# A change to a kernel

A Trainium2 kernel in raw Bass. Each change is traced through the code before it is run; then its result is given, and at the end why.

## The inputs

From the reference program:

~~~python
kernel_name = 'mk_gnn_ffn_d4_gnn_r8_9f68f3'
~~~

The reference program's inputs, by name, type and shape:

~~~text
x: float32 [2500, 256]
src: int32 [80000]
dst: int32 [80000]
L0_gnn_W_l: float32 [256, 256]
L0_gnn_W_r: float32 [256, 256]
L0_gnn_b_r: float32 [256]
L0_ffn_Wr: float32 [256, 8]
L0_ffn_br: float32 [8]
L0_ffn_W1: float32 [8, 256, 512]
L0_ffn_b1: float32 [8, 512]
L0_ffn_W2: float32 [8, 512, 256]
L0_ffn_b2: float32 [8, 256]
L0_ffn_gamma: float32 [256]
L0_ffn_beta: float32 [256]
L1_gnn_W: float32 [256, 256]
L1_gnn_b: float32 [256]
L1_gnn_gamma: float32 [256]
L1_gnn_beta: float32 [256]
L1_ffn_router_w1: float32 [256, 128]
L1_ffn_router_b1: float32 [128]
L1_ffn_router_w2: float32 [128, 6]
L1_ffn_router_b2: float32 [6]
L1_ffn_expert_w1: float32 [6, 256, 256]
L1_ffn_expert_b1: float32 [6, 256]
L1_ffn_expert_w2: float32 [6, 256, 256]
L1_ffn_expert_b2: float32 [6, 256]
L1_ffn_expert_w3: float32 [6, 256, 256]
L1_ffn_expert_b3: float32 [6, 256]
L2_gnn_W1: float32 [256, 1024]
L2_gnn_b1: float32 [1024]
L2_gnn_W2: float32 [1024, 256]
L2_gnn_b2: float32 [256]
L2_ffn_gamma: float32 [256]
L2_ffn_beta: float32 [256]
L2_ffn_Wr: float32 [256, 8]
L2_ffn_br: float32 [8]
L2_ffn_W1: float32 [8, 256, 512]
L2_ffn_b1: float32 [8, 512]
L2_ffn_W2: float32 [8, 512, 256]
L2_ffn_b2: float32 [8, 256]
L3_gnn_W: float32 [256, 64]
L3_gnn_Wl: float32 [4, 64]
L3_gnn_Wr: float32 [4, 64]
L3_gnn_b: float32 [64]
L3_ffn_Wr: float32 [256, 8]
L3_ffn_br: float32 [8]
L3_ffn_W1: float32 [8, 256, 256]
L3_ffn_b1: float32 [8, 256]
L3_ffn_g1: float32 [8, 256]
L3_ffn_be1: float32 [8, 256]
L3_ffn_m1: float32 [8, 256]
L3_ffn_v1: float32 [8, 256]
L3_ffn_W2: float32 [8, 256, 256]
L3_ffn_b2: float32 [8, 256]
L3_ffn_g2: float32 [8, 256]
L3_ffn_be2: float32 [8, 256]
L3_ffn_m2: float32 [8, 256]
L3_ffn_v2: float32 [8, 256]
L3_ffn_Wo: float32 [8, 256, 256]
L3_ffn_bo: float32 [8, 256]
~~~

## The kernel

This version passes the check below. Parts that the changes do not touch are left out, as marked.

~~~python
from contextlib import ExitStack
import concourse.bass as bass
from concourse import mybir
F32 = mybir.dt.float32
F16 = mybir.dt.float16
I32 = mybir.dt.int32
ALU = mybir.AluOpType
ACT = mybir.ActivationFunctionType
AX = mybir.AxisListType
P = 128
N = 2500
D = 256
DK = D // P
NT = -(-N // P)
NP = NT * P
BLK = 512
NB = NP // BLK
TB = BLK // P
E = 80000
GC = 5
# ... lines 21 to 26 stand in the diff
ds = bass.ds
class Steps:
    def __init__(self, eng, sem, base=0):
        self.eng, self.sem, self.n = eng, sem, base
    def step(self, ins):
        ins.then_inc(self.sem, 1)
        self.n = self.n + 1
    def join(self, ins):
        self.step(ins)
        self.eng.wait_ge(self.sem, self.n)
# ... lines 37 to 42 left out
def phase_setup(nc, m, x, src, dst):
    sem = nc.alloc_semaphore
    main_in, tail_in, edges_in = sem("main_in"), sem("tail_in"), sem("edges_in")
    tail_zeroed, made, dve_own = sem("tail_zeroed"), sem("consts_made"), sem("setup_dve")
    turned, turned_rng, turned_row = sem("edges_turned"), sem("range_turned"), sem("range_row")
    full = N // P
    with (
        nc.sbuf_tensor("edge_i", [P, 2, GC * P], I32) as edge_i,
        nc.sbuf_tensor("edge_f", [P, 2, GC * P], F32) as edge_f,
        nc.sbuf_tensor("bounds", [P, 2, NT], F32) as bounds,
        nc.sbuf_tensor("tile_low", [P, 2], F32) as tile_low,
        nc.sbuf_tensor("group_no", [P, 2, NG], F32) as group_no,
        nc.sbuf_tensor("bounds_row", [P, 2, NG], F32) as bounds_row,
        nc.sbuf_tensor("touch", [P, 3, NG], F32) as touch,
        nc.sbuf_tensor("ends", [P, 4], F32) as ends,
        nc.psum_tensor("turn_ps", [P, 4, 4, P], F32) as ps,
        nc.Block() as block,
    ):
        @block.sync
        def _(sp):
            sp.dma_start(edge_i[0:NG, 0, :], src.rearrange("(p e) -> p e", p=NG)).then_inc(edges_in, 16)
            sp.dma_start(edge_i[0:NG, 1, :], dst.rearrange("(p e) -> p e", p=NG)).then_inc(edges_in, 16)
            sp.dma_start(m.x[:, 0:full, :], x[0:full * P, :].rearrange("(t p) d -> p t d", p=P)).then_inc(main_in, 16)
            sp.wait_ge(tail_zeroed, 1)
            sp.dma_start(m.x[0:N - full * P, full, :], x[full * P:N, :]).then_inc(tail_in, 16)
            sp.wait_ge(main_in, 16)
            sp.wait_ge(tail_in, 16)
        @block.gpsimd
        def _(pool):
            own = Steps(pool, made)
            pool.memset(m.x[:, full, :], 0.0).then_inc(tail_zeroed, 1)
            own.step(pool.memset(m.ones[:, :], 1.0))
# ... lines 75 to 80 stand in the diff
                               allow_small_or_imprecise_dtypes=True))
            own.step(pool.iota(m.part_no[:, :], pattern=[[0, 1]], base=0, channel_multiplier=1,
                               allow_small_or_imprecise_dtypes=True))
            own.step(pool.iota(tile_low[:, 0:1], pattern=[[0, 1]], base=0, channel_multiplier=P,
                               allow_small_or_imprecise_dtypes=True))
            own.step(pool.iota(tile_low[:, 1:2], pattern=[[0, 1]], base=P, channel_multiplier=P,
                               allow_small_or_imprecise_dtypes=True))
# ... lines 88 to 92 left out
        def _(dve):
            own = Steps(dve, dve_own)
            dve.wait_ge(edges_in, 32)
            dve.memset(m.zeros16[:, :], 0.0)
# ... lines 97 to 121 left out
        def _(pe):
            pe.wait_ge(made, 3)
            pe.wait_ge(dve_own, 2)
            for i in range(2):
                for k in range(GC):
                    n = i * GC + k
                    pe.transpose(ps[:, n // 4, n % 4, 0:NG], edge_f[0:NG, i, k * P:(k + 1) * P],
                                 m.ident[0:NG, 0:NG]).then_inc(turned, 1)
            pe.wait_ge(dve_own, 5)
            for i in range(2):
                pe.transpose(ps[0:NT, 3, i, 0:NG], bounds[0:NG, i, :], m.ident[0:NG, 0:NG]).then_inc(turned_rng, 1)
            pe.wait_ge(dve_own, 15 + 10)
            for i in range(2):
                pe.transpose(ps[0:1, 3, 2 + i, 0:NT], ends[0:NT, 2 + i:3 + i], m.ident[0:NT, 0:NT]).then_inc(turned_row, 1)
def phase_counts(nc, m):
# ... lines 137 to 148 stand in the diff
    ):
        dst_no = m.src_no[:, HALF:HALF + P]
        @block.vector
        def _(dve):
            used = dve.alloc_register("groups_built")
            dve.reg_mov(used, 0)
            with dve.Fori(0, NT) as t:
                first = dve.value_load(m.ranges[0:1, 0, ds(t, 1)], min_val=0, max_val=NG - 1)
                last = dve.value_load(m.ranges[0:1, 1, ds(t, 1)], min_val=1, max_val=NG)
                with dve.Fori(first, last) as g:
                    n = dve.snap(used)
                    for j in range(GC):
                        dve.wait_ge(slot_free, n * GC + (j + 1))
                        dve.tensor_scalar(hot_dst[:, j, :], dst_no, m.dst_col[:, ds(g * GC + j, 1)], None, ALU.is_equal)
                        dve.tensor_scalar(hot_src[:, j, :], m.src_no[:, :], m.src_col[:, ds(g * GC + j, 1)], None,
                                          ALU.is_equal).then_inc(built, 1)
                    dve.reg_add(used, used, 1)
                dve.wait_ge(built, dve.snap(used) * GC)
                dve.tensor_scalar(m.dst_col[:, :], m.dst_col[:, :], -float(P), None, ALU.add).then_inc(moved, 1)
                dve.wait_ge(moved, t + 1)
        @block.tensor
        def _(pe):
# ... lines 171 to 184 stand in the diff
                        for b in range(NB):
                            mm = pe.matmul(acc[:, b, :], hot_dst[:, j, :], hot_src[:, j, b * BLK:(b + 1) * BLK],
                                           start=False, stop=False, skip_group_check=True)
# ... lines 188 to 226 stand in the diff
    own.join(dve.tensor_tensor(var, st[:, :, 2], st[:, :, 5], ALU.add))
    own.step(dve.tensor_scalar(mean, mean, 0.5, None, ALU.mult))
    own.step(dve.tensor_scalar(var, var, 1.0 / D, EPS, ALU.mult, ALU.add))
    own.join(dve.tensor_tensor(tmp, tmp, tmp, ALU.mult))
    own.join(dve.scalar_tensor_tensor(var, tmp, 0.25, var, ALU.mult, ALU.add))
def phase_norm(nc, m, name, src, out, outT=None, gamma=None, beta=None, scale=None, finish=None):
    sem = nc.alloc_semaphore
    dve_own, want_root, root, ready = (sem(f"{name}_{s}") for s in ("dve", "want_root", "root", "ready"))
    turned, turned_out, affine_in = (sem(f"{name}_{s}") for s in ("turned", "turned_out", "affine_in"))
    with (
        nc.sbuf_tensor(f"{name}_st", [P, NT, 6], F32) as st,
        nc.sbuf_tensor(f"{name}_mean", [P, NT], F32) as mean,
        nc.sbuf_tensor(f"{name}_var", [P, NT], F32) as var,
        nc.sbuf_tensor(f"{name}_tmp", [P, NT], F32) as tmp,
        nc.sbuf_tensor(f"{name}_gb", [P, 2, D], F32) as gb,
        nc.psum_tensor(f"{name}_ps", [P, 4, TB, P], F32) as ps,
        nc.Block() as block,
    ):
        @block.sync
        def _(sp):
            if gamma is not None:
                sp.dma_start(gb[:, 0, :], gamma.partition_broadcast(P)).then_inc(affine_in, 16)
                sp.dma_start(gb[:, 1, :], beta.partition_broadcast(P)).then_inc(affine_in, 16)
        @block.vector
        def _(dve):
            own = Steps(dve, dve_own)
            with dve.Fori(0, NT) as t:
                dve.bn_stats(st[:, ds(t, 1), :].rearrange("p a s -> p (a s)"),
                             src[:, ds(t, 1), :].rearrange("p a d -> p (a d)")).then_inc(dve_own, 1)
            own.n = NT
            dve.wait_ge(dve_own, NT)
            stats_steps(own, dve, st, mean[:, :], var[:, :], tmp[:, :])
            dve.tensor_copy(var[:, :], var[:, :]).then_inc(want_root, 1)
            dve.wait_ge(root, 1)
# ... lines 261 to 263 left out
            for t in range(NT):
                if t:
                    pass
                if gamma is None:
                    dve.tensor_scalar(out[:, t, :], src[:, t, :], mean[:, t:t + 1], tmp[:, t:t + 1],
                                      ALU.subtract, ALU.mult).then_inc(ready, 1)
# ... lines 270 to 273 left out
                last = dve.tensor_tensor(out[:, t, :], out[:, t, :], gb[:, 1, :], ALU.add)
                if finish:
                    own.join(last)
                    if finish == "relu_add":
                        last = dve.scalar_tensor_tensor(m.x[:, t, :], out[:, t, :], 0.0, m.x[:, t, :], ALU.max, ALU.add)
                    else:
                        last = dve.tensor_tensor(m.x[:, t, :], out[:, t, :], m.x[:, t, :], ALU.add)
                last.then_inc(ready, 1)
# ... lines 282 to 286 left out
        def _(act):
            act.wait_ge(want_root, 1)
            act.activation(var[:, :], var[:, :], ACT.Sqrt).then_inc(root, 1)
            if outT is not None:
                for b in range(NB):
                    for k in range(DK):
                        n = b * DK + k
                        act.wait_ge(turned, n + 1)
                        act.activation(outT[:, k, b * BLK:(b + 1) * BLK],
                                       ps[:, n % 4, :, :].rearrange("p q n -> p (q n)"), ACT.Copy).then_inc(turned_out, 1)
        @block.tensor
        def _(pe):
            if outT is not None:
                for b in range(NB):
                    pe.wait_ge(ready, (b + 1) * TB)
                    for k in range(DK):
                        n = b * DK + k
                        if n >= 4:
                            pe.wait_ge(turned_out, n - 3)
                        for q in range(TB):
                            mm = pe.transpose(ps[:, n % 4, q, :], out[:, b * TB + q, k * P:(k + 1) * P], m.ident[:, :])
# ... lines 308 to 318 stand in the diff
        def _(dve):
            own = Steps(dve, dve_own)
            own.step(dve.tensor_scalar(t4[:, 0, :], m.deg[:, :], 1.0, None, ALU.max))
            own.step(dve.tensor_scalar(t4[:, 1, :], m.deg[:, :], 1.0, None, ALU.add))
            own.step(dve.tensor_scalar(t4[:, 2, :], m.deg[:, :], 1e-12, None, ALU.max))
            own.join(dve.tensor_scalar(t4[:, 3, :], m.deg[:, :], 0.0, None, ALU.is_gt))
            own.step(dve.reciprocal(m.inv_count[:, :], t4[:, 0, :]))
            dve.wait_ge(root, 1)
# ... lines 327 to 332 stand in the diff
                for q in range(TB):
                    t = b * TB + q
                    ins = dve.tensor_scalar(dg[:, b % 2, q, :], m.ident[:, :], m.dinv[:, t:t + 1], None, ALU.mult)
                ins.then_inc(diag, 1)
        @block.scalar
        def _(act):
            act.wait_ge(dve_own, 4)
            act.activation(t4[:, 1:3, :], t4[:, 1:3, :], ACT.Sqrt).then_inc(root, 1)
            for b in range(NB):
                act.wait_ge(spread, b + 1)
# ... lines 343 to 348 stand in the diff
                    pe.wait_ge(copied, b - 1)
                pe.matmul(ps[:, b % 2, :], m.ones[:, :], dg[:, b % 2, :, :].rearrange("p q n -> p (q n)"),
                          start=True, stop=True).then_inc(spread, 1)
def phase_transpose_weights(nc, m, mats):
    sem = nc.alloc_semaphore
    loaded, turned, copied = (sem(f"wturn_{s}") for s in ("loaded", "turned", "copied"))
    with (
        nc.sbuf_tensor("wturn_in", [P, len(mats), DK, D], F32) as w_in,
        nc.psum_tensor("wturn_ps", [P, 2, DK, D], F32) as ps,
        nc.Block() as block,
    ):
        @block.sync
        def _(sp):
            for i, (w, _o) in enumerate(mats):
                sp.dma_start(w_in[:, i, :, :], rows(w)).then_inc(loaded, 16)
        @block.tensor
        def _(pe):
            pe.wait_ge(loaded, 16 * len(mats))
            for i in range(len(mats)):
                if i >= 2:
                    pe.wait_ge(copied, i - 1)
                for ko in range(DK):
                    for ki in range(DK):
                        mm = pe.transpose(ps[:, i % 2, ki, ko * P:(ko + 1) * P], w_in[:, i, ko, ki * P:(ki + 1) * P],
                                          m.ident[:, :])
                mm.then_inc(turned, 1)
        @block.vector
        def _(dve):
            for i, (_w, out_sb) in enumerate(mats):
                dve.wait_ge(turned, i + 1)
                dve.tensor_copy(out_sb[:, :, :], ps[:, i % 2, :, :]).then_inc(copied, 1)
# ... lines 380 to 389 stand in the diff
        nc.psum_tensor(f"{name}_ps", [P, DK, BLK], F32) as ps,
        nc.psum_tensor(f"{name}_lin", [P, TB, D], F32) as lin,
        nc.psum_tensor(f"{name}_lin2", [P, TB, D], F32) as lin2,
        nc.Block() as block,
    ):
        @block.sync
        def _(sp):
            if bias is not None:
                sp.dma_start(bias_sb[:, :], bias.partition_broadcast(P)).then_inc(bias_in, 16)
            for b in range(NB):
# ... lines 400 to 425 stand in the diff
                pe.wait_ge(lin_out, b)
                if kind == "mean":
                    pe.wait_ge(selfed, b + 1)
                    for q in range(TB):
                        for k in range(DK):
                            pe.matmul(lin2[:, q, :], own_x[:, k, q * P:(q + 1) * P], w_self[:, k, :],
                                      start=(k == 0), stop=(k == DK - 1))
                pe.wait_ge(agg_out, b + 1)
                for q in range(TB):
                    for k in range(DK):
                        mm = pe.matmul(lin[:, q, :], agg[:, k, q * P:(q + 1) * P], w[:, k, :],
                                       start=(k == 0), stop=(k == DK - 1))
# ... lines 438 to 443 stand in the diff
                act.wait_ge(lin_mm, b)
# ... lines 445 to 453 stand in the diff
            for b in range(NB):
# ... lines 455 to 462 stand in the diff
                    t = b * TB + q
                    if kind == "mean":
                        own.join(dve.scalar_tensor_tensor(m.x[:, t, :], lin[:, q, :], m.inv_count[:, t:t + 1],
                                                          m.x[:, t, :], ALU.mult, ALU.add))
                        own.join(dve.tensor_tensor(m.x[:, t, :], lin2[:, q, :], m.x[:, t, :], ALU.add))
                        ins = dve.tensor_tensor(m.x[:, t, :], m.x[:, t, :], bias_sb[:, :], ALU.add)
                    else:
                        ins = dve.scalar_tensor_tensor(m.o[:, t, :], lin[:, q, :], m.dinv_loop[:, t:t + 1],
                                                       bias_sb[:, :], ALU.mult, ALU.add)
                ins.then_inc(lin_out, 1)
def softmax_steps(own, dve, exp, lg, top, tmp, T, EX):
    def wide(a):
        return a.unsqueeze(2).to_broadcast([P, T, EX])
    own.join(dve.tensor_reduce(top, lg, AX.X, ALU.max))
    own.join(dve.tensor_tensor(lg, lg, wide(top), ALU.subtract))
# ... lines 478 to 501 left out
def phase_route(nc, m, name, kind, EX, wr, br, bout, dest, base, wr1=None, br1=None):
    sem = nc.alloc_semaphore
    T = 1 if kind == "mean" else NT
    loaded, dve_own, act_own, want_exp, exped, pe_own, pe_hid, act_hid, w_ready, mixed, added, w_turned = (
        sem(f"{name}_{s}") for s in ("loaded", "dve", "act", "want_exp", "exped", "pe", "pe_hid", "act_hid",
# ... lines 507 to 509 left out
    with ExitStack() as ctx:
        sb = lambda n, shape, dt=F32: ctx.enter_context(nc.sbuf_tensor(f"{name}_{n}", shape, dt))
# ... lines 512 to 524 left out
        psl = ctx.enter_context(nc.psum_tensor(f"{name}_psl", [P, NT, EX], F32))
        psh = ctx.enter_context(nc.psum_tensor(f"{name}_psh", [P, 2, BLK], F32))
        pst = ctx.enter_context(nc.psum_tensor(f"{name}_pst", [P, 2, TB, P], F32))
        psm = ctx.enter_context(nc.psum_tensor(f"{name}_psm", [P, 2, BLK], F32))
        block = ctx.enter_context(nc.Block())
# ... lines 530 to 532 left out
        def _(sp):
            sp.dma_start(wr_sb[:, :, :], rows(wr)).then_inc(loaded, 16)
            sp.dma_start(br_sb[:, :], br.partition_broadcast(P)).then_inc(loaded, 16)
            sp.dma_start(bo_sb[0:EX, :], bout).then_inc(loaded, 16)
            if kind == "mlp":
                sp.dma_start(w1_sb[:, :, :], rows(wr1)).then_inc(loaded, 16)
                sp.dma_start(b1_sb[:, :], per_partition(br1), allow_slow_non_contiguous=True).then_inc(loaded, 16)
        @block.tensor
        def _(pe):
            pe.wait_ge(loaded, 16 * nload)
            if kind == "mean":
                pe.wait_ge(w_ready, 1)
                for k in range(DK):
                    mm = pe.matmul(psl[:, 0, :], mean_w[:, k, :], wr_sb[:, k, :], start=(k == 0), stop=(k == DK - 1))
                mm.then_inc(pe_own, 1)
            elif kind == "mlp":
                for b in range(NB):
                    if b >= 2:
                        pe.wait_ge(act_hid, b - 1)
                    for k in range(DK):
                        mm = pe.matmul(psh[:, b % 2, :], w1_sb[:, k, :], m.xT[:, k, b * BLK:(b + 1) * BLK],
                                       start=(k == 0), stop=(k == DK - 1))
                    mm.then_inc(pe_hid, 1)
                for t in range(NT):
                    pe.wait_ge(act_hid, t // TB + 1)
                    mm = pe.matmul(psl[:, t, :], hid[:, t * P:(t + 1) * P], wr_sb[:, 0, :], start=True, stop=True)
                mm.then_inc(pe_own, 1)
            else:
                for t in range(NT):
                    for k in range(DK):
                        mm = pe.matmul(psl[:, t, :], m.xT[:, k, t * P:(t + 1) * P], wr_sb[:, k, :],
                                       start=(k == 0), stop=(k == DK - 1))
                mm.then_inc(pe_own, 1)
            pe.wait_ge(w_ready, 2 if kind == "mean" else 1)
            for b in range(NB):
                if b >= 2:
                    pe.wait_ge(w_turned, b - 1)
                for q in range(TB):
                    mm = pe.transpose(pst[0:EX, b % 2, q, :], m.wd[:, b * TB + q, 0:EX], m.ident[:, :])
                mm.then_inc(pe_own, 1)
            for t in range(NT):
# ... lines 574 to 576 left out
                pe.matmul(psm[:, t % 2, 0:D], wT[0:EX, t, :], bo_sb[0:EX, :], start=True, stop=True).then_inc(mixed, 1)
        @block.scalar
        def _(act):
            if kind == "mlp":
                act.wait_ge(loaded, 16 * nload)
                for b in range(NB):
                    act.wait_ge(pe_hid, b + 1)
                    act.activation(hid[:, b * BLK:(b + 1) * BLK], psh[:, b % 2, :], ACT.Relu,
                                   bias=b1_sb[:, 0:1]).then_inc(act_hid, 1)
            exps = {"mean": [lg, lg, s.d], "mlp": [lg, s.d], "top": [s.d], "dense": [lg]}[kind]
            for i, what in enumerate(exps):
                ap = what if what is s.d else lg[:, :, :]
                act.wait_ge(want_exp, i + 1)
                act.activation(ap, ap, ACT.Exp).then_inc(exped, 1)
            for b in range(NB):
                act.wait_ge(pe_own, 1 + b + 1)
                act.activation(wT[0:EX, b * TB:(b + 1) * TB, :], pst[0:EX, b % 2, :, :], ACT.Copy).then_inc(w_turned, 1)
# ... lines 594 to 642 left out
def phase_experts(nc, m, name, EX, func, widths, mats, biases, dest, weight=None, picked=False, bn=None):
    sem = nc.alloc_semaphore
# ... lines 645 to 657 left out
    with ExitStack() as ctx:
        sb = lambda n, shape, dt=F32: ctx.enter_context(nc.sbuf_tensor(f"{name}_{n}", shape, dt))
# ... lines 660 to 666 left out
            kept = [nc.dram_tensor(f"{name}_kept{i}", (P, 2, EX * FT[i]), F32, kind="Internal").ap() for i in range(NH)]
        h_ps = [ctx.enter_context(nc.psum_tensor(f"{name}_hps{i}", [P, FT[i], BLK], F32)) for i in range(NH)]
        y_ps = ctx.enter_context(nc.psum_tensor(f"{name}_yps", [P, TB, BLK], F32))
        block = ctx.enter_context(nc.Block())
        per_pair = 2 * NB
        pairs = EX // 2
        def load_pair(eng, e2):
            for u in range(2):
                e = e2 * 2 + u
                if picked:
# ... lines 677 to 679 left out
                    for k in range(FT[0]):
                        at = bass.IndirectOffsetOnAxis(ap=m.w2_rows[:, u, k:k + 1], axis=0)
# ... lines 682 to 694 left out
        def _(sp):
            if picked:
                return
            if bn is not None:
                for i in range(NH):
                    for j, v in enumerate((biases[i],) + bn[i]):
                        sp.dma_start(v_rows[i][:, j, :], v.rearrange("e (f p) -> (e f) p", p=P)).then_inc(bn_in, 16)
                sp.wait_ge(bn_dve, 3)
                for i in range(NH):
                    sp.dma_start(kept[i], v_sb[i][:, 0:2, :]).then_inc(bn_kept, 16)
                sp.wait_ge(bn_kept, 16 * NH)
            load_pair(sp, 0)
            if pairs > 1:
                with sp.Fori(1, pairs) as e2:
                    load_pair(sp, e2)
        @block.gpsimd
        def _(pool):
            if picked:
                load_pair(pool, 0)
# ... lines 714 to 746 left out
            def pair(e2, more):
                for v in range(per_pair):
                    if NH == 2:
                        layer1(e2, v)
                    if v + 1 < per_pair:
                        layer0(e2, v + 1)
                    elif more:
                        layer0(e2 + 1, 0)
                    last(e2, v)
# ... lines 756 to 793 left out
            def pair(e2, more):
                for v in range(per_pair):
                    if NH == 2:
                        hidden(1, e2, v)
                    if v + 1 < per_pair:
                        hidden(0, e2, v + 1)
                    elif more:
                        hidden(0, e2 + 1, 0)
# ... lines 802 to 848 left out
def phase_add_row(nc, m, name, row):
    sem = nc.alloc_semaphore
    row_in = sem(f"{name}_in")
    with nc.sbuf_tensor(f"{name}_row", [P, D], F32) as r, nc.Block() as block:
        @block.sync
        def _(sp):
            sp.dma_start(r[:, :], row.partition_broadcast(P)).then_inc(row_in, 16)
        @block.vector
        def _(dve):
            dve.wait_ge(row_in, 16)
            dve.tensor_tensor(m.x[:, :, :], m.x[:, :, :], r[:, :].unsqueeze(1).to_broadcast([P, NT, D]), ALU.add)
def phase_attention(nc, m, W, Wl, Wr, b):
    H, DO = 4, 64
    DA = DO + 1
    QN = NT // 4
    sem = nc.alloc_semaphore
# ... lines 865 to 869 left out
    with ExitStack() as ctx:
        def sb(n, shape, dt=F32):
            return ctx.enter_context(nc.sbuf_tensor(f"att_{n}", shape, dt))
# ... lines 873 to 880 left out
        top = sb("top", [P, H])
# ... lines 882 to 890 left out
        ps = ctx.enter_context(nc.psum_tensor("att_ps", [P, 8, BLK], F32))
        with nc.Block() as block:
            @block.sync
            def _(sp):
                sp.dma_start(w_sb[:, :, :], rows(W)).then_inc(w_in, 16)
                for i, w in enumerate((Wl, Wr)):
                    sp.dma_start(wlr[:, i, :], w.rearrange("h d -> d h"), allow_slow_non_contiguous=True).then_inc(w_in, 16)
                sp.dma_start(bias[:, :], b.partition_broadcast(P)).then_inc(w_in, 16)
            @block.tensor
            def _(pe):
                pe.wait_ge(w_in, 64)
                for c in range(NB):
                    if c >= 2:
                        pe.wait_ge(xl_out, c - 1)
                    for k in range(DK):
                        mm = pe.matmul(ps[0:DO, c % 2, :], w_sb[:, k, :], m.xT[:, k, c * BLK:(c + 1) * BLK],
# ... lines 907 to 917 left out
                for t in range(NT):
                    pe.transpose(ps[:, 2 + t // 8, (t % 8) * DO:(t % 8 + 1) * DO], xlT[:, t * P:(t + 1) * P],
                                 m.ident[0:DO, 0:DO])
                    mm = pe.matmul(ps[:, 5, t * 2 * H:(t + 1) * 2 * H], xlT[:, t * P:(t + 1) * P],
# ... lines 922 to 965 left out
        with nc.Block() as block:
            @block.sync
            def _(sp):
                with sp.Fori(0, NB) as c:
                    for i in range(4):
                        sp.wait_ge(scored_d, c * NT + (i * QN + 1))
                        sp.wait_ge(scored_p, c * NT + (i * QN + 1))
                        sp.dma_start(a_sb[:, i % 2, :, :],
                                     m.A[i * QN:(i + 1) * QN, :, ds(c * BLK, BLK)].rearrange("t p n -> p t n")
                                     ).then_inc(a_in[i % 2], 16)
# ... lines 976 to 983 left out
            def _(dve):
                dve.sem_inc(scored_d, QN + 1)
                dve.sem_inc(fin_done, 1)
# ... lines 987 to 992 left out
                def finish(c, q):
# ... lines 994 to 1008 left out
                    dve.scalar_tensor_tensor(xt, fin[:, :, :].rearrange("p h d -> p (h d)"), -1.0, xt, ALU.add,
                                             ALU.add).then_inc(fin_done, 1)
# ... lines 1011 to 1026 left out
            def _(pool):
                pool.sem_inc(scored_p, QN + 1)
                with pool.Fori(0, NB) as c:
                    for s in range(NT):
                        pool.wait_ge(gained, c * (NT * H) + (s * H + (H - HD)))
                        pool.wait_ge(o_mm, c * (NT * H) + (s * H + 1))
                        score(pool, c, s, HD, H, scored_p)
            @block.scalar
            def _(act):
                act.sem_inc(o_out, 1)
                def exps(c):
                    for q in range(TB):
                        act.wait_ge(min_done, c * TB + (q + 1))
                        act.activation(neg[:, :, :], neg[:, :, :], ACT.Exp).then_inc(exp_done, 1)
                def copy(c):
                    act.wait_ge(o_mm, c * (NT * H) + (NT * H + H + 1))
                    act.activation(oT[:, :, :], ps[0:DA, 0:H, :], ACT.Copy).then_inc(o_out, 1)
                copy(0)
                with act.Fori(1, NB) as c:
                    exps(c - 1)
                    copy(c)
                exps(NB - 1)
            @block.tensor
            def _(pe):
                pe.sem_inc(o_mm, H + 1)
                def turn(c, q):
                    pe.wait_ge(fin_done, c * TB + max(0, q - 1) + (1 if q else 0))
                    for h in range(H):
                        mm = pe.transpose(ps[:, 4 + q % 2, h * DA:(h + 1) * DA], oT[:, h, q * P:(q + 1) * P],
                                          m.ident[0:DA, 0:DA])
                    mm.then_inc(o_turn, 1)
# ... lines 1058 to 1068 left out
                with pe.Fori(1, NB) as c:
                    one_block(c, True)
                pe.wait_ge(o_out, NB + 1)
                for q in range(TB):
                    turn(NB - 1, q)
def phase_store(nc, m, out):
    stored = nc.alloc_semaphore("stored")
    full = N // P
    with nc.Block() as block:
        @block.sync
        def _(sp):
            sp.dma_start(out[0:full * P, :].rearrange("(t p) d -> p t d", p=P), m.x[:, 0:full, :]).then_inc(stored, 16)
            sp.dma_start(out[full * P:N, :], m.x[0:N - full * P, full, :]).then_inc(stored, 16)
            sp.wait_ge(stored, 32)
# ... lines 1083 to 1089 stand in the diff
        m.x = sb("x_tok", [P, NT, D])
        m.xn = sb("xn_tok", [P, NT, D])
# ... lines 1092 to 1103 stand in the diff
        m.pair_w = sb("pair_w", [P, 2])
        m.w1_rows, m.w2_rows = sb("w1_rows", [P, 2, DK], I32), sb("w2_rows", [P, 2, FH // P], I32)
        m.wl, m.wr, m.wg = (sb(n, [P, DK, D]) for n in ("wl_t", "wr_t", "wg_t"))
        def expert_mats(*ws):
            return [lambda e, w=w: w[ds(e, 1), :, :].rearrange("a (k p) n -> p (a k) n", p=P) for w in ws]
        def expert_bias(*bs):
            return [lambda e, b=b: b[ds(e, 1), :].rearrange("a (k p) -> p (a k)", p=P) for b in bs]
        phases = [
# ... lines 1112 to 1115 left out
            lambda: phase_norm(nc, m, "n0", m.x, m.xn, m.xT),
            lambda: phase_gather(nc, m, "g0", m.xn, "mean", m.wl, m.wr, i["L0_gnn_b_r"]),
            lambda: phase_norm(nc, m, "n1", m.x, m.xn, m.xT),
# ... lines 1119 to 1172 left out
~~~

## The check

Each version is built for the chip and then run in the instruction-level simulator with its race detector on. The run must end, and the outputs must be finite and agree with the reference within bounds. A version can fail by a data race, a semaphore race, a deadlock, NaN or inf, wrong values, a read of memory that it has not written, or a refusal by the build. The simulator fills memory that was never written with NaN and refuses most reads of bytes that still belong to an earlier tile.

## Change 1, to the kernel above

~~~diff
--- before.py
+++ after.py
@@ -21,6 +21,9 @@
 NG = E // (GC * P)
 HALF = NP // 2
 FH = 512
+EXACT16 = 2048.0
+Y_SCALE = 2048.0
+AGG_SCALE = 2.0 / Y_SCALE
 EPS = 1e-5
 EXP_TOP = 88.7
 BIG = 3.0e38
@@ -75,6 +78,7 @@
             own.join(pool.memset(m.ident[:, :], 0.0))
             own.join(pool.affine_select(out=m.ident[:, :], in_=m.ident[:, :], compare_op=ALU.not_equal, fill=1.0,
                                         base=0, pattern=[[-1, P]], channel_multiplier=1))
+            pool.tensor_scalar(m.half16[:, :], m.ident[:, :], 0.5, None, ALU.mult)
             own.step(pool.iota(m.src_no[:, :], pattern=[[1, NP]], base=-HALF, channel_multiplier=0,
                                allow_small_or_imprecise_dtypes=True))
             own.step(pool.iota(m.expert_no[:, :, :], pattern=[[0, NT], [1, 8]], base=-8, channel_multiplier=0,
@@ -137,12 +141,16 @@
     sem = nc.alloc_semaphore
     built, slot_free, summed = sem("onehots_built"), sem("onehots_used"), sem("counts_summed")
     row_out, turned, turned_out = sem("counts_copied"), sem("counts_turned"), sem("turned_copied")
-    row_stored, turned_stored, moved = sem("counts_stored"), sem("turned_stored"), sem("dst_moved")
+    row_stored = [sem(f"counts_stored{u}") for u in range(2)]
+    high_stored, low_stored = sem("high_stored"), sem("low_stored")
+    low_done, moved = sem("low_done"), sem("dst_moved")
     with (
         nc.sbuf_tensor("hot_dst", [P, GC, P], F16) as hot_dst,
         nc.sbuf_tensor("hot_src", [P, GC, NP], F16) as hot_src,
-        nc.sbuf_tensor("count_row", [P, NP], F32) as count_row,
+        nc.sbuf_tensor("count_row", [P, 2, NP], F32) as count_row,
         nc.sbuf_tensor("count_turn", [P, NT, P], F32) as count_turn,
+        nc.sbuf_tensor("turn_high", [P, NT, P], F16) as high,
+        nc.sbuf_tensor("turn_low", [P, NT, P], F16) as low,
         nc.psum_tensor("count_ps", [P, NB, BLK], F32) as acc,
         nc.psum_tensor("cturn_ps", [P, 3, TB, P], F32) as tps,
         nc.Block() as block,
@@ -171,14 +179,14 @@
             used = pe.alloc_register("groups_used")
             pe.reg_mov(used, 0)
             pe.sem_inc(slot_free, GC)
-            with pe.Fori(0, NT) as t:
+            def sums(t):
                 pe.wait_ge(row_out, t + 1)
                 for b in range(NB):
                     pe.matmul(acc[:, b, :], m.zeros16[:, :], m.src_no[:, b * BLK:(b + 1) * BLK],
                               start=True, stop=False, skip_group_check=True)
                 first = pe.value_load(m.ranges[0:1, 0, ds(t, 1)], min_val=0, max_val=NG - 1)
                 last = pe.value_load(m.ranges[0:1, 1, ds(t, 1)], min_val=1, max_val=NG)
-                with pe.Fori(first, last) as g:
+                with pe.Fori(first, last):
                     n = pe.snap(used)
                     for j in range(GC):
                         pe.wait_ge(built, n * GC + (j + 1))
@@ -188,39 +196,82 @@
                         mm.then_inc(slot_free, 1)
                     pe.reg_add(used, used, 1)
                 for b in range(NB):
-                    mm = pe.matmul(acc[:, b, :], m.zeros16[:, :], m.src_no[:, b * BLK:(b + 1) * BLK],
+                    mm = pe.matmul(acc[:, b, 0:2], m.zeros16[:, :], m.src_no[:, 0:2],
                                    start=False, stop=True, skip_group_check=True)
                 mm.then_inc(summed, 1)
+            def turn(t, u):
                 pe.wait_ge(row_out, t + 2)
                 for b in range(NB):
                     pe.wait_ge(turned_out, t * NB + max(1, b - 1))
                     for q in range(TB):
                         s = b * TB + q
-                        mm = pe.transpose(tps[:, b % 3, q, :], count_row[:, s * P:(s + 1) * P], m.ident[:, :])
+                        mm = pe.transpose(tps[:, b % 3, q, :], count_row[:, u, s * P:(s + 1) * P], m.ident[:, :])
                     mm.then_inc(turned, 1)
+            sums(0)
+            with pe.Fori(0, NT // 2 - 1) as i:
+                sums(i * 2 + 1)
+                turn(i * 2, 0)
+                sums(i * 2 + 2)
+                turn(i * 2 + 1, 1)
+            sums(NT - 1)
+            turn(NT - 2, 0)
+            turn(NT - 1, 1)
         @block.scalar
         def _(act):
             act.sem_inc(row_out, 1)
             act.sem_inc(turned_out, 1)
-            with act.Fori(0, NT) as t:
+            def copy_row(t, u, stored):
+                if stored is not None:
+                    act.wait_ge(row_stored[u], stored)
                 act.wait_ge(summed, t + 1)
-                act.activation(count_row[:, :], acc[:, :, :].rearrange("p b n -> p (b n)"), ACT.Copy,
+                act.activation(count_row[:, u, :], acc[:, :, :].rearrange("p b n -> p (b n)"), ACT.Copy,
                                accum_out=m.deg[:, ds(t, 1)]).then_inc(row_out, 1)
+            def copy_turned(t):
+                act.wait_ge(high_stored, t * 16 + 16)
+                act.wait_ge(low_done, t + 1)
                 for b in range(NB):
                     act.wait_ge(turned, t * NB + (b + 1))
-                    act.activation(count_turn[:, b * TB:(b + 1) * TB, :], tps[:, b % 3, :, :], ACT.Copy).then_inc(turned_out, 1)
-                act.wait_ge(row_stored, t * 16 + 16)
-                act.wait_ge(turned_stored, t * 16 + 16)
+                    act.activation(high[:, b * TB:(b + 1) * TB, :], tps[:, b % 3, :, :], ACT.Copy, scale=0.5)
+                    act.activation(count_turn[:, b * TB:(b + 1) * TB, :], tps[:, b % 3, :, :], ACT.Copy,
+                                   scale=0.5).then_inc(turned_out, 1)
+            copy_row(0, 0, None)
+            with act.Fori(0, NT // 2 - 1) as i:
+                copy_row(i * 2 + 1, 1, i * 16 + 16)
+                copy_turned(i * 2)
+                copy_row(i * 2 + 2, 0, i * 16 + 16)
+                copy_turned(i * 2 + 1)
+            copy_row(NT - 1, 1, NT // 2 * 16)
+            copy_turned(NT - 2)
+            copy_turned(NT - 1)
+        @block.gpsimd
+        def _(pool):
+            pool.sem_inc(low_done, 1)
+            with pool.Fori(0, NT) as t:
+                pool.wait_ge(turned_out, (t + 1) * NB + 1)
+                pool.wait_ge(low_stored, t * 16 + 16)
+                pool.tensor_tensor(low[:, :, :], count_turn[:, :, :], high[:, :, :], ALU.subtract).then_inc(low_done, 1)
         @block.sync
         def _(sp):
-            with sp.Fori(0, NT) as t:
-                sp.wait_ge(row_out, t + 2)
-                sp.dma_start(m.A[ds(t, 1), :, :].rearrange("a p n -> (a p) n"), count_row[:, :]).then_inc(row_stored, 16)
-                sp.wait_ge(turned_out, (t + 1) * NB + 1)
-                sp.dma_start(m.AT[ds(t, 1), :, :].rearrange("a p n -> (a p) n"),
-                             count_turn[:, :, :].rearrange("p s n -> p (s n)")).then_inc(turned_stored, 16)
-            sp.wait_ge(row_stored, NT * 16)
-            sp.wait_ge(turned_stored, NT * 16)
+            def pair(tiles):
+                return tiles.rearrange("(a u) p n -> a u p n", u=2)
+            sp.sem_inc(row_stored[1], 16)
+            sp.sem_inc(high_stored, 16)
+            sp.sem_inc(low_stored, 16)
+            with sp.Fori(0, NT // 2) as i:
+                for u in range(2):
+                    t = i * 2 + u
+                    sp.wait_ge(row_out, t + 2)
+                    sp.dma_start(pair(m.A)[ds(i, 1), u, :, :].rearrange("a p n -> (a p) n"), count_row[:, u, :]).then_inc(row_stored[u], 16)
+                    sp.wait_ge(turned_out, (t + 1) * NB + 1)
+                    sp.dma_start(pair(m.AT_high)[ds(i, 1), u, :, :].rearrange("a p n -> (a p) n"),
+                                 high[:, :, :].rearrange("p s n -> p (s n)")).then_inc(high_stored, 16)
+                    sp.wait_ge(low_done, t + 2)
+                    sp.dma_start(pair(m.AT_low)[ds(i, 1), u, :, :].rearrange("a p n -> (a p) n"),
+                                 low[:, :, :].rearrange("p s n -> p (s n)")).then_inc(low_stored, 16)
+            sp.wait_ge(row_stored[0], NT // 2 * 16)
+            sp.wait_ge(row_stored[1], NT // 2 * 16 + 16)
+            sp.wait_ge(high_stored, NT * 16 + 16)
+            sp.wait_ge(low_stored, NT * 16 + 16)
 def stats_steps(own, dve, st, mean, var, tmp):
     own.step(dve.tensor_tensor(mean, st[:, :, 1], st[:, :, 4], ALU.add))
     own.step(dve.tensor_tensor(tmp, st[:, :, 1], st[:, :, 4], ALU.subtract))
@@ -308,11 +359,14 @@
                         mm.then_inc(turned, 1)
 def phase_degrees(nc, m):
     sem = nc.alloc_semaphore
-    dve_own, root, spread, diag, copied = (sem(f"deg_{s}") for s in ("dve", "root", "spread", "diag", "copied"))
+    dve_own, root, spread, diag, copied, topped, top_turned = (
+        sem(f"deg_{s}") for s in ("dve", "root", "spread", "diag", "copied", "topped", "top_turned"))
     with (
         nc.sbuf_tensor("deg_t", [P, 4, NT], F32) as t4,
         nc.sbuf_tensor("deg_diag", [P, 2, TB, P], F32) as dg,
+        nc.sbuf_tensor("deg_top", [P, 2], F32) as top,
         nc.psum_tensor("deg_ps", [P, 2, BLK], F32) as ps,
+        nc.psum_tensor("deg_top_ps", [P, BLK], F32) as top_ps,
         nc.Block() as block,
     ):
         @block.vector
@@ -327,6 +381,10 @@
             own.step(dve.reciprocal(m.dinv_loop[:, :], t4[:, 1, :]))
             own.join(dve.reciprocal(t4[:, 2, :], t4[:, 2, :]))
             own.join(dve.tensor_tensor(m.dinv[:, :], t4[:, 2, :], t4[:, 3, :], ALU.mult))
+            dve.tensor_reduce(top[:, 0:1], m.deg[:, :], AX.X, ALU.max).then_inc(topped, 1)
+            dve.wait_ge(top_turned, 1)
+            own.join(dve.tensor_reduce(top[0:1, 1:2], top_ps[0:1, 0:P], AX.X, ALU.max))
+            own.join(dve.tensor_scalar(m.has_low[0:1, 0:1], top[0:1, 1:2], EXACT16, None, ALU.is_gt))
             for b in range(NB):
                 if b >= 2:
                     dve.wait_ge(spread, b - 1)
@@ -343,6 +401,8 @@
                 act.activation(m.dinv_row[:, b * BLK:(b + 1) * BLK], ps[:, b % 2, :], ACT.Copy).then_inc(copied, 1)
         @block.tensor
         def _(pe):
+            pe.wait_ge(topped, 1)
+            pe.transpose(top_ps[0:1, 0:P], top[:, 0:1], m.ident[:, :]).then_inc(top_turned, 1)
             for b in range(NB):
                 pe.wait_ge(diag, b + 1)
                 if b >= 2:
@@ -380,10 +440,13 @@
 def phase_gather(nc, m, name, y, kind, w=None, w_self=None, bias=None):
     sem = nc.alloc_semaphore
     at_in = [sem(f"{name}_at_in{i}") for i in range(2)]
-    agg_mm, agg_out, lin_mm, lin_out, bias_in, looped, selfed = (
-        sem(f"{name}_{s}") for s in ("agg_mm", "agg_out", "lin_mm", "lin_out", "bias_in", "looped", "selfed"))
+    agg_mm, agg_out, lin_mm, lin_out, bias_in, selfed, y_high, y_low, low_in, low_used = (
+        sem(f"{name}_{s}") for s in ("agg_mm", "agg_out", "lin_mm", "lin_out", "bias_in", "selfed", "y_high", "y_low",
+                                     "low_in", "low_used"))
     with (
-        nc.sbuf_tensor(f"{name}_at", [P, 2, TB, NT, P], F32) as at,
+        nc.sbuf_tensor(f"{name}_at", [P, 2, TB, NT, P], F16) as at,
+        nc.sbuf_tensor(f"{name}_at_low", [P, TB, NT, P], F16) as at_low,
+        nc.sbuf_tensor(f"{name}_y", [P, 2, NT, D], F16) as y2,
         nc.sbuf_tensor(f"{name}_agg", [P, DK, BLK], F32) as agg,
         nc.sbuf_tensor(f"{name}_self", [P, DK, BLK], F32) as own_x,
         nc.sbuf_tensor(f"{name}_bias", [P, D], F32) as bias_sb,
@@ -400,26 +463,44 @@
                 if b >= 2:
                     sp.wait_ge(agg_mm, b - 1)
                 sp.dma_start(at[:, b % 2, :, :, :].rearrange("p q s n -> p q (s n)"),
-                             m.AT[b * TB:(b + 1) * TB, :, :].rearrange("t p n -> p t n")).then_inc(at_in[b % 2], 16)
-        @block.gpsimd
-        def _(pool):
-            if kind == "loop":
-                for b in range(NB):
-                    pool.wait_ge(at_in[b % 2], 16 * (b // 2 + 1))
-                    for q in range(TB):
-                        spot = at[:, b % 2, q, b * TB + q, :]
-                        pool.tensor_tensor(spot, spot, m.ident[:, :], ALU.add).then_inc(looped, 1)
+                             m.AT_high[b * TB:(b + 1) * TB, :, :].rearrange("t p n -> p t n")).then_inc(at_in[b % 2], 16)
+                with sp.Fori(0, sp.value_load(m.has_low[0:1, 0:1], min_val=0, max_val=1)):
+                    if b:
+                        sp.wait_ge(low_used, b)
+                    sp.dma_start(at_low[:, :, :, :].rearrange("p q s n -> p q (s n)"),
+                                 m.AT_low[b * TB:(b + 1) * TB, :, :].rearrange("t p n -> p t n")).then_inc(low_in, 16)
         @block.tensor
         def _(pe):
             for b in range(NB):
                 pe.wait_ge(at_in[b % 2], 16 * (b // 2 + 1))
-                if kind == "loop":
-                    pe.wait_ge(looped, TB * (b + 1))
-                pe.wait_ge(agg_out, b)
+                if b:
+                    pe.wait_ge(agg_out, b)
+                last = [(NT - 1, 1)]
                 for k in range(DK):
                     for s in range(NT):
-                        mm = pe.matmul(ps[:, k, :], y[:, s, k * P:(k + 1) * P], at[:, b % 2, :, s, :],
-                                       start=(s == 0), stop=(s == NT - 1))
+                        if b == 0:
+                            pe.wait_ge(y_low, s // TB + 1)
+                        for part in range(2):
+                            if (s, part) not in last:
+                                pe.matmul(ps[:, k, :], y2[:, part, s, k * P:(k + 1) * P], at[:, b % 2, :, s, :],
+                                          start=(s == 0 and part == 0), stop=False, skip_group_check=True)
+                    if kind == "loop":
+                        for q in range(TB):
+                            for part in range(2):
+                                pe.matmul(ps[:, k, q * P:(q + 1) * P], y2[:, part, b * TB + q, k * P:(k + 1) * P],
+                                          m.half16[:, :], start=False, stop=False, skip_group_check=True)
+                with pe.Fori(0, pe.value_load(m.has_low[0:1, 0:1], min_val=0, max_val=1)):
+                    pe.wait_ge(low_in, 16 * (b + 1))
+                    for k in range(DK):
+                        for s in range(NT):
+                            for part in range(2):
+                                mm = pe.matmul(ps[:, k, :], y2[:, part, s, k * P:(k + 1) * P], at_low[:, :, s, :],
+                                               start=False, stop=False, skip_group_check=True)
+                    mm.then_inc(low_used, 1)
+                for k in range(DK):
+                    for s, part in last:
+                        mm = pe.matmul(ps[:, k, :], y2[:, part, s, k * P:(k + 1) * P], at[:, b % 2, :, s, :],
+                                       start=False, stop=True, skip_group_check=True)
                 mm.then_inc(agg_mm, 1)
                 if kind == "keep":
                     continue
@@ -438,6 +519,9 @@
                 mm.then_inc(lin_mm, 1)
         @block.scalar
         def _(act):
+            for c in range(NB):
+                act.activation(y2[:, 0, c * TB:(c + 1) * TB, :], y[:, c * TB:(c + 1) * TB, :], ACT.Copy,
+                               scale=Y_SCALE).then_inc(y_high, 1)
             if kind == "keep":
                 return
             for b in range(NB):
@@ -445,9 +529,13 @@
                 if kind == "mean":
                     act.activation(own_x[:, :, :], m.xT[:, :, b * BLK:(b + 1) * BLK], ACT.Copy).then_inc(selfed, 1)
                 act.wait_ge(agg_mm, b + 1)
-                act.activation(agg[:, :, :], ps[:, :, :], ACT.Copy).then_inc(agg_out, 1)
+                act.activation(agg[:, :, :], ps[:, :, :], ACT.Copy, scale=AGG_SCALE).then_inc(agg_out, 1)
         @block.vector
         def _(dve):
+            for c in range(NB):
+                dve.wait_ge(y_high, c + 1)
+                dve.scalar_tensor_tensor(y2[:, 1, c * TB:(c + 1) * TB, :], y[:, c * TB:(c + 1) * TB, :], Y_SCALE,
+                                         y2[:, 0, c * TB:(c + 1) * TB, :], ALU.mult, ALU.subtract).then_inc(y_low, 1)
             if bias is not None:
                 dve.wait_ge(bias_in, 16)
             own = Steps(dve, sem(f"{name}_dve"))
@@ -455,8 +543,9 @@
                 if kind == "keep":
                     dve.wait_ge(agg_mm, b + 1)
                     cut = slice(b * BLK, (b + 1) * BLK)
-                    dve.tensor_tensor(m.xT[:, :, cut], ps[:, :, :],
-                                      m.dinv_row[:, cut].unsqueeze(1).to_broadcast([P, DK, BLK]), ALU.mult).then_inc(agg_out, 1)
+                    dve.scalar_tensor_tensor(m.xT[:, :, cut], ps[:, :, :], AGG_SCALE,
+                                             m.dinv_row[:, cut].unsqueeze(1).to_broadcast([P, DK, BLK]), ALU.mult,
+                                             ALU.mult).then_inc(agg_out, 1)
                     continue
                 dve.wait_ge(lin_mm, b + 1)
                 for q in range(TB):
@@ -1083,7 +1172,7 @@
 def program(nc, i, out, upto=99):
     m = Mem()
     m.A = nc.dram_tensor("counts", (NT, P, NP), F32, kind="Internal").ap()
-    m.AT = nc.dram_tensor("counts_t", (NT, P, NP), F32, kind="Internal").ap()
+    m.AT_high, m.AT_low = (nc.dram_tensor(f"counts_t_{n}", (NT, P, NP), F16, kind="Internal").ap() for n in ("high", "low"))
     with ExitStack() as ctx:
         def sb(name, shape, dt=F32):
             return ctx.enter_context(nc.sbuf_tensor(name, shape, dt))
@@ -1092,12 +1181,13 @@
         m.xT = sb("x_feat", [P, DK, NP])
         m.o = sb("o_tok", [P, NT, D])
         m.ident, m.ones = sb("ident", [P, P]), sb("ones", [P, P])
-        m.zeros16 = sb("zeros16", [P, P], F16)
+        m.zeros16, m.half16 = sb("zeros16", [P, P], F16), sb("half16", [P, P], F16)
         m.src_no = sb("src_no", [P, NP], F16)
         m.expert_no = sb("expert_no", [P, NT, 8])
         m.part_no = sb("part_no", [P, 1])
         m.src_col, m.dst_col = sb("src_col", [P, GC * NG]), sb("dst_col", [P, GC * NG])
         m.ranges = sb("ranges", [1, 2, NT], I32)
+        m.has_low = sb("has_low", [1, 1], I32)
         m.deg, m.inv_count, m.dinv_loop, m.dinv = (sb(n, [P, NT]) for n in ("deg", "inv_count", "dinv_loop", "dinv"))
         m.dinv_row = sb("dinv_row", [P, NP])
         m.wd = sb("route_w", [P, NT, 8])
~~~

### Trace

1. Hunks in order.
 - Constants EXACT16, Y_SCALE, AGG_SCALE.
 - Setup: a Pool write of `m.half16`.
 - Counts: `row_stored` becomes two semaphores; `high_stored`, `low_stored`, `low_done` are new; `count_row` gets two slots; `high` and `low` are F16; PE and ACT are software-pipelined, SP's loop takes two tiles a trip, and a Pool stream is added.
 - Degrees: `top`, `top_ps`, `m.has_low`.
 - Gather: F16 `at`, `at_low`, `y2`; the Pool block goes; a low pass in a `Fori` up to `m.has_low` is added; scaling on ACT and DVE.
 - Program: `AT_high`/`AT_low`, `half16`, `has_low`.

2. Constants: NT=20, NB=5, TB=4, NP=2560, DK=2. SBUF in gather: `at` was 2*4*20*128*4 = 81920 B. It is now 40960, plus `at_low` 20480, plus `y2` 20480, which is 81920 again. Persistent growth is 256 B plus a few bytes. Counts uses 1280+25600+20480+10240+5120+5120 = 67840 B. PSUM: counts 5+3 = 8 banks, degrees 2+1, gather 2+2+2. All are within eight.

3. `pool.tensor_scalar(m.half16...)` carries no increment. Is its input ready? `ident` was made by `own.join(pool.affine_select(...))`, which waits. `made` counts do not shift, so `pe.wait_ge(made, 3)` keeps its meaning. Later Pool iotas do increment, and the first reader is a gather phase, after this block.

4. Counts, `acc` ownership. `row_out` starts at 1 and copy_row(t) brings it to t+2. `sums(t)` waits t+1: sums(0) passes, sums(1) needs copy_row(0), sums(19) needs 20, which is copy_row(18). The closing zero matmul now covers `acc[:, b, 0:2]`; it adds 0 to two columns, and `summed` follows it. The Trainium skill says matmuls complete in program order and that `last_mm` acts as a plain accumulate, so narrowing it leaves the values intact.

5. `count_row` reuse. Could copy_row overwrite a slot still being stored or turned? Slot 1: t=1 waits `row_stored[1]` 16, the initial `sp.sem_inc`; t=3 waits 32, store 1; t=19 waits 160 = 16 + nine stores. Slot 0: t=2 waits 16, store 0; t=18 (i=8) waits 144, nine stores t=0..16. For PE readers, copy_row(2i+2) follows copy_turned(2i), whose `act.wait_ge(turned, t * NB + (b + 1))` shows turn(2i) done. copy_row(2i+1) follows copy_turned(2i-1) of the preceding trip. Both directions are covered.

6. `tps` banks. turn(t) at b=0 waits `turned_out` 5t+1, meaning all older copies are done; b=3 waits 5t+2, copy 0; b=4 waits 5t+3, copy 1. The `high` activation also reads the bank without an increment, but the `count_turn` activation after it on the same strict FIFO increments. The old counts code orders the unmarked `hot_dst` write by the next DVE increment in the same fashion.

7. `high`, `count_turn`, `low`. ACT at t waits `high_stored` 16t+16 (t=0: initial; t=1: store 0) and `low_done` t+1 (Pool finished t-1). Pool at t waits `turned_out` 5(t+1)+1, so all five chunks are written, and `low_stored` 16t+16. SP stores `low` after `low_done` t+2. Each DMA semaphore therefore has one store in flight, so no wait can be filled by two DMAs' partial increments. Final waits 160, 176, 336, 336 equal the totals.

8. Cycle check. PE: sums0, sums1, turn0, sums2, turn1. ACT: row0, row1, turned0, row2, turned1. sums2 needs row1, row2 needs sums2 and store 0, turned1 needs turn1, high store 0 and Pool 0. SP takes row, high, low of t; its low wait needs only Pool at t. At the tail, sums19 needs row18, row19 precedes turned18 and turned19, and PE's turns 18 and 19 need them in that order. Every dependency points backward in this order.

9. `pair(m.A)[ds(i, 1), u, :, :].rearrange("a p n -> (a p) n")`: the a stride is now 2*P*NP, not P*NP. Is the merge legal? The a dimension has size 1, so the addresses are representable as 128 rows; whether the builder's merge ignores a unit dimension's stride is not printed. It remains a build risk.

10. Degrees. DVE reduces `deg` to `top`, PE transposes [128,1] into `top_ps[0:1, 0:P]`, DVE reduces and compares, joining between steps. `root` needs only `dve_own` 4, reached earlier, and PE's first wait `topped` is reached before DVE waits `top_turned`. `has_low` is written in full. `g0` uses `inv_count` from this same phase, so the flag precedes it too. The order list itself is partly left out.

11. Gather, y split. ACT writes chunk c, DVE waits c+1, PE waits `y_low` s//TB+1 for b=0, so both parts exist. For a plain layer norm |y| stays below 16, and 16*2048 = 32768 fits F16. `half` counts times scaled y times 2/2048 restores the value; a count up to 2048 is exact in F16, and beyond that degree the residue pass runs. `half16` adds 0.5*y on the loop diagonal, replacing the removed Pool add and its `looped` waits, which had no other user shown.

12. PSUM group. `start` is true only at s=0, part 0, on the whole bank `ps[:, k, :]`; k picks separate banks. The loop and low matmuls add where bits are already set. The deferred (19,1) ends each bank. `agg_out` b still guards reuse, and `agg_mm` after the last matmul covers `at`.

13. Low loop. SP b waits `low_used` b, PE waits `low_in` 16(b+1), one DMA at a time. With a flag of 0, if a loop ran once regardless, `AT_low` holds written zeros on that path and both sides would still pair up.

14. Operand legality: Pool touches SBUF only; the keep-path `scalar_tensor_tensor` has one PSUM input; matmuls have both sides F16. Each gather takes three more semaphores; whether they fit is not formable here, nor is the count of registers from repeated `value_load`.

15. No value, ordering or wait fault was met. The riskiest new access is `count_row[:, u, :]` rewritten under PE and DMA readers, closed by `act.wait_ge(row_stored[u], stored)` and the `turned` waits. What remains is build acceptance: the unit-dimension merge, and semaphore or register counts. A pass is forecast.

Verdict before the run: it passes the check (chance of passing: 73 in 100).

### Result

The version passed the check.

## Why change 1 passed

A near version was refused by the build:

~~~text
ValueError: I-938: Engine Pool is invalid for TensorScalarPtr instruction. Must be DVE. A scalar_tensor_tensor runs only on the Vector engine (DVE), and the compiler refuses the program. Use nc.vector.scalar_tensor_tensor
  line 1242, in program: phase()
  line 1199, in <lambda>: lambda: phase_counts(nc, m),
  line 244, in phase_counts: @block.gpsimd
  line 250, in _: pool.scalar_tensor_tensor(low[:, :, :], count_turn[:, :, :], 0.5, high[:, :, :], ALU.mult,
~~~

From that version to this one (the hunks that bear on the fault; 3 others are left out):

~~~diff
--- before.py
+++ after.py
@@ -232,12 +233,13 @@
                     act.wait_ge(turned, t * NB + (b + 1))
                     act.activation(high[:, b * TB:(b + 1) * TB, :], tps[:, b % 3, :, :], ACT.Copy, scale=0.5)
-                    act.activation(count_turn[:, b * TB:(b + 1) * TB, :], tps[:, b % 3, :, :], ACT.Copy).then_inc(turned_out, 1)
-            copy_row(0, 0)
+                    act.activation(count_turn[:, b * TB:(b + 1) * TB, :], tps[:, b % 3, :, :], ACT.Copy,
+                                   scale=0.5).then_inc(turned_out, 1)
+            copy_row(0, 0, None)
             with act.Fori(0, NT // 2 - 1) as i:
-                copy_row(i * 2 + 1, 1)
+                copy_row(i * 2 + 1, 1, i * 16 + 16)
                 copy_turned(i * 2)
-                copy_row(i * 2 + 2, 0)
+                copy_row(i * 2 + 2, 0, i * 16 + 16)
                 copy_turned(i * 2 + 1)
-            copy_row(NT - 1, 1)
+            copy_row(NT - 1, 1, NT // 2 * 16)
             copy_turned(NT - 2)
             copy_turned(NT - 1)
@@ -248,9 +250,10 @@
                 pool.wait_ge(turned_out, (t + 1) * NB + 1)
                 pool.wait_ge(low_stored, t * 16 + 16)
-                pool.scalar_tensor_tensor(low[:, :, :], count_turn[:, :, :], 0.5, high[:, :, :], ALU.mult,
-                                          ALU.subtract).then_inc(low_done, 1)
+                pool.tensor_tensor(low[:, :, :], count_turn[:, :, :], high[:, :, :], ALU.subtract).then_inc(low_done, 1)
         @block.sync
         def _(sp):
-            sp.sem_inc(row_stored, 16)
+            def pair(tiles):
+                return tiles.rearrange("(a u) p n -> a u p n", u=2)
+            sp.sem_inc(row_stored[1], 16)
             sp.sem_inc(high_stored, 16)
             sp.sem_inc(low_stored, 16)
~~~

The residue on Pool is where the build could most easily have refused this change. Pool computes `low` from two tensors, and the halving has to happen somewhere.

The near version asked Pool for all of it: `pool.scalar_tensor_tensor(low[:, :, :], count_turn[:, :, :], 0.5, high[:, :, :], ALU.mult,`. The message states the deciding rule: a scalar_tensor_tensor runs only on DVE. No printed skill page states it.

This version uses `pool.tensor_tensor(low[:, :, :], count_turn[:, :, :], high[:, :, :], ALU.subtract)`. The factor 0.5 moves to the ACT copy that writes `count_turn` with `scale=0.5`. Both inputs are then half counts, so `low` is still the half count minus its F16 rounding. Changing the Pool line alone would have subtracted a half count from a whole one (not run).

The `row_stored` split lies in the same diff but has no part in the message. By the code, slot `u` gets its own semaphore: `row_stored[1]` reaches 160 after the initial 16 and nine stores, and `row_stored[0]` reaches 144 before row 18. The near version used one semaphore for both slots; it never ran past the build, so no run shows what that would have done. The pass settles nothing about a chip.

The trace in hindsight. The forecast was right. 

Steps 5 to 8 decided it: slot reuse, bank reuse, one store in flight per DMA semaphore and the wait order all recount correctly, ending in 160, 176, 336 and 336.

Step 14 checked Pool's memory ("Pool touches SBUF only") but not whether Pool accepts the opcode, which is where the near version was refused.

The pass settles the build doubts of steps 9, 14 and 15: the unit-dimension merge was accepted and the semaphores and registers fitted. Step 10 leaned in part on the left-out phase list. Step 11 bounded |y| for a plain layer norm only; the inputs of the other gathers are not printed.

To carry over. When arithmetic moves onto Pool, check that Pool accepts the opcode as well as the memory: a scalar_tensor_tensor is DVE only. If a factor is moved to another engine to avoid it, recheck the scale of every operand.
